# A change to a kernel

A Trainium2 kernel in raw Bass. Each change is traced through the code before it is run; then its result is given, and at the end why.

## The inputs

From the reference program:

~~~python
kernel_name = 'mk_gnn_preln_d4_gnn_r8_98f856'
~~~

The reference program's inputs, by name, type and shape:

~~~text
x: float32 [6250, 256]
src: int32 [100000]
dst: int32 [100000]
edge_type_11: int32 [100000]
L0_gnn_W_l: float32 [256, 256]
L0_gnn_W_r: float32 [256, 256]
L0_gnn_att: float32 [4, 64]
L0_gnn_bias: float32 [256]
L0_gnn_W1: float32 [256, 256]
L0_gnn_b1: float32 [256]
L0_gnn_W2: float32 [256, 256]
L0_gnn_b2: float32 [256]
L0_gnn_gamma1: float32 [256]
L0_gnn_beta1: float32 [256]
L0_gnn_gamma2: float32 [256]
L0_gnn_beta2: float32 [256]
L1_gnn_weight: float32 [256, 256]
L1_gnn_bias: float32 [256]
L1_gnn_alpha: float32 [11, 1]
L2_gnn_W1_msg: float32 [256, 256]
L2_gnn_b1_msg: float32 [256]
L2_gnn_W1_self: float32 [256, 256]
L2_gnn_b1_self: float32 [256]
L2_gnn_W2_msg: float32 [256, 256]
L2_gnn_b2_msg: float32 [256]
L2_gnn_W2_self: float32 [256, 256]
L2_gnn_b2_self: float32 [256]
L3_gnn_W_u: float32 [8, 256]
L3_gnn_b_u: float32 [8]
L3_gnn_W_v: float32 [8, 256]
~~~

## The kernel

This version passes the check below. Parts that the changes do not touch are left out, as marked.

~~~python
from contextlib import ExitStack
import numpy as np
import concourse.bass as bass
from concourse import mybir
F32 = mybir.dt.float32
I32 = mybir.dt.int32
BF16 = mybir.dt.bfloat16
ALU = mybir.AluOpType
ACT = mybir.ActivationFunctionType
AX = mybir.AxisListType
P = 128
N, D, E = (6250, 256, 100000)
NT = -(-N // P)
NP = NT * P
TAIL = N - (NT - 1) * P
ET = 784
EP = ET * P
PAIRS = ET // 2
NV = PAIRS + NT - 1
S = 2 * NV
SB = -(-S // P)
SP_ = SB * P
VP = SP_ // 2
VG = 4
NU = NV // VG
GS = 2 * VG
EG = 4
NEG = ET // EG
RG, RG0 = (6, 8)
EROWS = ET - (SB - 1) * P
HEADS0, HEADS3 = (4, 8)
WT = D + HEADS3
RELS = 11
LN_EPS = BN_EPS = 1e-05
BIG = 1e+30
GT = 7
ND = NP + P
RING = 4
CHAINS = 8
assert NV % VG == 0 and ET % 8 == 0 and NT == GT * GT and (TAIL > 0) and EROWS > 0
class Count:
    def __init__(self, sem):
        self.sem, self.base = (sem, 0)
class U:
    def __init__(self, val, c):
        self.val, self.c = (val, c)
class Turn:
    def __init__(self, val, c, total, inside):
        self.val, self.c, self.total, self.inside = val, c, total, inside
    def has(self, lag):
        return self.inside or 0 <= self.c - lag < self.total
    def at(self, lag):
        return U(self.val - lag, self.c - lag)
def turns(eng, total, body, lag, steady=None):
    first = -(-lag // body) * body
    loops = max(0, ((steady or total) - first) // body)
    if loops < 2:
        first, loops = total + lag, 0
    for v in range(first):
        yield Turn(v, v, total, False)
    if loops:
        with eng.Fori(0, loops) as i:
            for k in range(body):
                yield Turn(i * body + (first + k), first + k, total, True)
        for v in range(first + loops * body, total + lag):
            yield Turn(v, v, total, False)
def build(nc, t, out):
    with ExitStack() as top:
# ... lines 69 to 72 left out
        def sb(name, shape, dt=F32, ctx=top):
            return ctx.enter_context(nc.sbuf_tensor(own(name), shape, dt))
# ... lines 75 to 94 left out
        gidx = sb('gidx', [P, ET], I32)
        rel = sb('rel', [P, S])
        visits = sb('visits', [1, 5, VP], I32)
        node_of, pair_of, slot_of, group_of, slot0_of = (visits[0:1, k, :] for k in range(5))
        visits_by = sb('visits_by_group', [1, NEG], I32)
# ... lines 100 to 109 left out
        T0, T1, T2, T3 = (dram(f'table{i}', [NP, D]) for i in range(4))
        T4 = dram('table4', [NP, WT])
# ... lines 112 to 126 left out
        own_v, own_a, own_p = (sem(f's_own_{k}') for k in 'vap')
# ... lines 128 to 146 left out
        ring_free = [sem(f's_ring_free{b}') for b in range(RG0)]
# ... lines 148 to 150 left out
        def of_visits(eng, table, v0, regs, top):
            eng.load(regs, table[0:1, bass.ds(v0, len(regs))])
# ... lines 153 to 156 left out
        def at_tile(view, v):
            return view[:, bass.ds(v, 1), :].rearrange('p a c -> p (a c)')
# ... lines 159 to 169 left out
        with ExitStack() as ctx:
            pss = [bank(f'ps_m{i}', ctx) for i in range(2)]
            keys_i = part(A, 0, [ET]).bitcast(I32)
# ... lines 173 to 175 left out
            ers = sb('edge_rows_i', [P, SB, 3 * P], I32, ctx)
            ere = part(A, 2000, [SB, 2 * P]).bitcast(I32)
# ... lines 178 to 184 left out
            step_i = part(A, 9200, [SB]).bitcast(I32)
            et_i = part(A, 9300, [SB]).bitcast(I32)
# ... lines 187 to 193 left out
            with phase() as block:
                @block.sync
                def _(sp):
# ... lines 197 to 199 left out
                    sp.dma_start(ere[0:EROWS, SB - 1, :], t['edge_tiles'][(SB - 1) * P:ET, 0:2 * P]).then_inc(s_meta, 16)
# ... lines 201 to 225 left out
                def _(g):
                    g.memset(ident[:, :], 0.0).then_inc(own_p, 1)
                    g.wait_ge(own_p, 1)
                    g.sem_inc(own_p, -1)
# ... lines 230 to 233 left out
                    g.affine_select(out=ident[:, :], in_=ident[:, :], compare_op=ALU.not_equal, fill=1.0, base=0, pattern=[[-1, P]], channel_multiplier=1).then_inc(own_p, 1)
                    g.wait_ge(own_p, 1)
                    g.sem_inc(own_p, -1)
# ... lines 237 to 239 left out
                    top_edge = g.to_reg(ET - 1)
                    for c in range(SB):
                        g.indirect_dma_start(out=ers[:, c, :], out_offset=None, in_=t['edge_tiles'], in_offset=bass.IndirectOffsetOnAxis(ap=et_i[:, c:c + 1], axis=0), bounds_check=top_edge, oob_is_err=True).then_inc(s_tiles, 16)
# ... lines 243 to 245 left out
                def _(v):
# ... lines 247 to 301 left out
                    for c in range(SB):
                        n = min(P, ET - c * P)
                        v.wait_ge(tr_full[1], 1)
                        v.sem_inc(tr_full[1], -1)
                        v.tensor_copy(gidx[:, c * P:c * P + n], pss[1][:, 0:n])
# ... lines 307 to 311 left out
                    v.tensor_scalar(visits[0:1, 4, :], visits[0:1, 1, :], 2 * RG0 - 1, None, ALU.bitwise_and)
# ... lines 313 to 318 left out
                    v.scalar_tensor_tensor(out=visits[0:1, 2, :], in0=visits[0:1, 2, :], scalar=float(-2 * RG), in1=visits[0:1, 1, :], op0=ALU.mult, op1=ALU.add)
# ... lines 320 to 387 left out
        def ln_stats(view):
            with ExitStack() as ctx:
                st = sb('ln_parts', [P, NT, 6], F32, ctx)
                with phase() as block:
                    @block.vector
                    def _(v):
                        def stats(u):
                            v.bn_stats(st[:, bass.ds(u.val, 1), :].rearrange('p a c -> p (a c)'), at_tile(view, u.val))
# ... lines 396 to 431 left out
        def dense_loop(nsrc, ncols, wload, pre, post, mid_bias=False, nrows=0, save=None, beside=None, self_stages=(), gpsimd=None, prepare=None):
            with ExitStack() as ctx:
# ... lines 434 to 442 left out
                with phase() as block:
                    @block.sync
                    def _(sp):
# ... lines 446 to 450 left out
                        if save:
                            for g in range(GT):
                                sp.wait_ge(s_add.sem, 2 + (g + 1) * GT + s_add.base)
                                for table, view in save:
                                    sp.dma_start(table[g * GT * P:(g + 1) * GT * P, :].rearrange('(t p) c -> p t c', p=P), view[:, g * GT:(g + 1) * GT, :]).then_inc(s_st.sem, 16)
# ... lines 456 to 600 left out
        def ln_pre(view, keep=None):
            def pre(a, u, hs):
                scale, bias = (rstd[:, bass.ds(u.val, 1)], nmr[:, bass.ds(u.val, 1)])
# ... lines 604 to 611 left out
        def segment_softmax(LG, logits, heads, room, peak=None, beside=None, by_step=False):
# ... lines 613 to 624 left out
            with ExitStack() as ctx:
# ... lines 626 to 629 left out
                for h0 in range(0, heads, H):
                    mine = logits[:, :, h0:h0 + H]
                    with phase() as block:
# ... lines 633 to 698 left out
                        def _(v):
# ... lines 700 to 743 left out
                            for c in range(SB):
                                b = c % 2
                                full, free, from_ = (mid_full, src_free, psE) if by_step else (res_full, res_free, ps)
# ... lines 747 to 751 left out
                                v.sem_inc(free[b], 1)
# ... lines 753 to 878 left out
        def one_hot(v, hot, s):
            return v.tensor_scalar(hot, iota[:, :], rel[:, bass.ds(s, 1)], None, ALU.is_equal)
        def weighted_one_hot(v, hot, s, wgt):
            return v.tensor_scalar(hot, iota[:, :], rel[:, bass.ds(s, 1)], wgt[:, bass.ds(s, 1)], ALU.is_equal, ALU.mult)
        def rows_count(name, n=2):
            return [Count(sem(f's_rows_{name}{b}')) for b in range(n)]
        def add_visits(v, u, regs, acc, ps, width, nbank):
            nt = of_visits(v, node_of, u.val * VG, regs, NT - 1)
            for j in range(VG):
                v.wait_ge(step_full, 1)
                v.sem_inc(step_full, -1)
                v.wait_ge(s_add.sem, u.val * VG + (j + nbank) + s_add.base)
                dst_ = at_tile(acc, nt[j])
                v.tensor_tensor(dst_, dst_, ps[(u.c * VG + j) % nbank][:, 0:width], ALU.add).then_inc(s_add.sem, 1)
        def zero_acc(v, acc_flat, nbank):
            v.memset(acc_flat, 0.0).then_inc(own_v, 1)
            v.wait_ge(own_v, 1)
            v.sem_inc(own_v, -1)
            s_add_start(v, nbank)
        def s_add_start(v, nbank):
            v.sem_inc(s_add.sem, nbank)
        def landed_groups(sp, s_rows, used, unused, ring, keep=None, kept=None):
            behind = ring // 2
            def group(u):
                b = u.c % ring
                sp.wait_ge(s_rows[b].sem, (u.val - b) // ring * (16 * EG) + 16 * EG + s_rows[b].base)
                if keep:
                    keep(u, b)
                sp.sem_inc(s_landed.sem, 1)
            def release(u):
                b = u.c % ring
                done = sp.value_load(visits_by[0:1, bass.ds(u.val, 1)], min_val=1, max_val=NV)
                if kept:
                    kept(u, b)
                sp.wait_ge(used.sem, done + (used.base + unused))
                sp.sem_inc(ring_free[b], 1)
            for b in range(ring):
                sp.sem_inc(ring_free[b], 1)
            for t_ in turns(sp, NEG, ring, behind):
                if t_.has(0):
                    group(t_.at(0))
                if t_.has(behind):
                    release(t_.at(behind))
# ... lines 922 to 940 stand in the diff
                if fold:
                    parts = part(fold[1], 0, [2, CHAINS + 1, D])
                    total = part(fold[1], 2 * (CHAINS + 1) * D, [D])
                if own:
                    W = sb('own_weights', [P, 2, D], F32, ctx)
                    ownb = sb('own_bias', [P, D], F32, ctx)
                    h_tile = sb('own_tile', [P, D], F32, ctx)
                    hT = sb('own_T', [P, 2, P], F32, ctx)
                    psH = bank('ps_own_T', ctx)
                    psW = bank('ps_own', ctx)
                def beside(u):
                    return u.c % 2 == 0 and (not isinstance(u.val, int) or u.val // 2 < NT)
                with phase() as block:
                    @block.sync
                    def _(sp):
                        if weighted:
                            load(sp, wgt[:, :], wgt_d)
                        if fold:
                            for b in (0, 1):
                                load(sp, parts[:, b, CHAINS, :], bcast_row(fold[0]))
                        if own:
                            load(sp, W[:, :, :], kchunks(t[own[1]]))
                            load(sp, ownb[:, :], bcast_row(t[own[2]]))
                        if weighted or fold or own:
                            loaded(sp)
                            sp.sem_inc(aux_full[0], 1)
                            sp.sem_inc(aux_full[1], 1)
                        landed_groups(sp, s_rows, s_add, NB, RG)
                    @block.scalar
                    def _(a):
                        def sums_in(u):
                            b = u.c // 2 % 2
                            if beside(u):
                                a.wait_ge(src_free[b], 1)
                                a.sem_inc(src_free[b], -1)
                                a.dma_start(parts[:, b, 0:CHAINS, :], scat.rearrange('(k n) c -> n k c', k=CHAINS)[bass.ds(u.val * (P // 2), P), :, :]).then_inc(s_load[b].sem, 16)
                        def own_fill(u):
                            if beside(u):
                                a.activation(h_tile[:, :], at_tile(own[0], u.val // 2), ACT.Copy).then_inc(mid_full[0], 1)
                        def own_copyT(u):
                            if beside(u):
                                a.wait_ge(tr_full[0], 1)
                                a.sem_inc(tr_full[0], -1)
                                a.activation(hT[:, :, :].rearrange('p k n -> p (k n)'), psH[:, 0:2 * P], ACT.Copy).then_inc(lhs_full[0], 1)
                        if own:
                            for t_ in turns(a, NU, 2, 1, steady=2 * (NT - 1)):
                                if t_.has(0):
                                    own_fill(t_.at(0))
                                if t_.has(1):
                                    own_copyT(t_.at(1))
                        if fold:
                            for t_ in turns(a, 2 * NT, 4, 0):
# ... lines 993 to 999 stand in the diff
                        def multiply(u):
                            b = u.c % 2
                            slot = of_visits(te, slot_of, u.val * VG, slots, 2 * RG - 1)
                            group = of_visits(te, group_of, u.val * VG, groups, NEG)
                            te.wait_ge(hot_full[b], 1)
                            te.sem_inc(hot_full[b], -1)
                            for j in range(VG):
                                te.wait_ge(s_landed.sem, (group[j] & 255) + s_landed.base)
                                te.wait_ge(s_add.sem, u.val * VG + (j + 1) + s_add.base)
                                for k in (0, 1):
                                    x = te.matmul(ps[(u.c * VG + j) % NB][:, 0:width], hot[:, b, 2 * j + k, :], at_tile(G, slot[j] * 2 + k), start=k == 0, stop=k == 1)
                                x.then_inc(step_full, 1)
                        def own_trans(u):
                            if beside(u):
                                te.wait_ge(mid_full[0], 1)
                                te.sem_inc(mid_full[0], -1)
                                for k in (0, 1):
                                    x = te.transpose(psH[:, k * P:(k + 1) * P], h_tile[:, k * P:(k + 1) * P], ident[:, :])
                                x.then_inc(tr_full[0], 1)
                        def own_mm(u):
                            if beside(u):
                                te.wait_ge(lhs_full[0], 1)
                                te.sem_inc(lhs_full[0], -1)
                                for k in (0, 1):
                                    x = te.matmul(psW[:, 0:D], hT[:, k, :], W[:, k, :], start=k == 0, stop=k == 1)
                                x.then_inc(res_full[0], 1)
                        if own:
                            te.wait_ge(aux_full[1], 1)
                            te.sem_inc(aux_full[1], -1)
                            for t_ in turns(te, NU, 2, 0, steady=2 * (NT - 1)):
                                own_trans(t_.at(0))
                                multiply(t_.at(0))
                                own_mm(t_.at(0))
                        else:
                            if weighted:
                                te.wait_ge(aux_full[1], 1)
                                te.sem_inc(aux_full[1], -1)
                            for t_ in turns(te, NU, 2, 0):
                                multiply(t_.at(0))
                    @block.vector
                    def _(v):
                        regs = registers(v, f'nt_{name}', VG)
                        if width > D:
                            v.memset(G[:, :, D:width], 1.0).then_inc(own_v, 1)
# ... lines 1044 to 1052 left out
                        def hots(u):
                            b = u.c % 2
                            if weighted:
                                for j in range(GS):
                                    x = weighted_one_hot(v, hot[:, b, j, :], u.val * GS + j, wgt)
                            else:
                                for j in range(GS):
                                    x = one_hot(v, hot[:, b, j, :], u.val * GS + j)
# ... lines 1061 to 1083 left out
                        if fold:
                            for b in (0, 1):
                                v.sem_inc(src_free[b], 1)
                            for t_ in turns(v, NU, 4, 1, steady=2 * (NT - 1)):
                                if t_.has(0):
                                    hots(t_.at(0))
                                if t_.has(0):
                                    fold_sum(t_.at(0))
                                if t_.has(1):
                                    adds(t_.at(1))
                                if t_.has(0):
                                    fold_add(t_.at(0))
                            for b in (0, 1):
                                v.wait_ge(src_free[b], 1)
                                v.sem_inc(src_free[b], -1)
                        elif own:
                            for t_ in turns(v, NU, 2, 1, steady=2 * (NT - 1)):
                                if t_.has(0):
                                    hots(t_.at(0))
                                if t_.has(1):
                                    adds(t_.at(1))
                                if t_.has(1):
                                    own_out(t_.at(1))
                        else:
                            for t_ in turns(v, NU, 2, 1):
                                if t_.has(0):
                                    hots(t_.at(0))
                                if t_.has(1):
                                    adds(t_.at(1))
            s_add.base += NV + NB
            s_landed.base += NEG
            for b in range(RG):
                s_rows[b].base += 16 * EG * len(range(b, NEG, RG))
            if fold:
                for b in (0, 1):
                    s_load[b].base += 16 * len(range(b, NT, 2))
        def attention_fetch0(LG, attc, room):
            G = part(room, 0, [RG0 * EG, D])
            rows_by = part(room, RG0 * EG * D, [2, GS * P // 2]).bitcast(BF16)
            spread = part(room, RG0 * EG * D + GS * P, [2, GS * P])
            s_rows = rows_count('att0_', RG0)
            s_keep = [Count(sem(f's_keep{b}')) for b in range(RG0)]
# ... lines 1126 to 1131 stand in the diff
                psF = [bank(f'psF{b}', ctx) for b in (0, 1)]
                psL = [bank(f'psL{b}', ctx) for b in (0, 1)]
                with phase() as block:
                    @block.sync
                    def _(sp):
                        sp.wait_ge(ping, 1)
                        sp.sem_inc(ping, -1)
                        for h in range(HEADS0):
                            load(sp, attc[h % 2 * 64:h % 2 * 64 + 64, h // 2, h:h + 1], t['L0_gnn_att'][h:h + 1, :].rearrange('a c -> c a'), allow_slow_non_contiguous=True)
                        loaded(sp)
                        sp.sem_inc(pong, 1)
                        def keep(u, b):
                            sp.dma_start(Eb[bass.ds(u.val * 2, 2), :, :].rearrange('a p c -> p a c'), G[:, b * EG:(b + 1) * EG, :].rearrange('p (a k) c -> p a (k c)', k=2)).then_inc(s_keep[b].sem, 16)
                        def kept(u, b):
                            sp.wait_ge(s_keep[b].sem, (u.val - b) // RG0 * 16 + 16 + s_keep[b].base)
# ... lines 1147 to 1153 stand in the diff
                            if u.c % VG:
                                return
                            b = u.c // VG % 2
                            a.wait_ge(row_free[b], 1)
                            a.sem_inc(row_free[b], -1)
                            a.dma_start(rows_by[:, b, :], rrow_d[bass.ds(u.val * 2, GS), :].rearrange('(a q) e -> a (q e)', a=1).partition_broadcast(P).rearrange('p a e -> p (a e)')).then_inc(s_row_in[b], 16)
                        def copyF(u):
                            b = u.c % 2
                            a.wait_ge(mid_full[b], 1)
                            a.sem_inc(mid_full[b], -1)
                            a.activation(featT[:, b].rearrange('p k n -> p (k n)'), psF[b][:, :], ACT.Copy).then_inc(act_full[b], 1)
                        for t_ in turns(a, NV, 2 * VG, 9):
                            if t_.has(0):
                                rows_in(t_.at(0))
                            if t_.has(9):
                                copyF(t_.at(9))
                    @block.tensor
                    def _(te):
                        regs = registers(te, 'nt_att0', VG)
                        def fetch_xr(u):
                            b, ub = (u.c % 2, u.c // VG % 2)
                            if u.c % VG == 0:
                                te.wait_ge(hot_ready[ub], 1)
                                te.sem_inc(hot_ready[ub], -1)
                            nt = te.snap(regs[u.c % VG], min_val=0, max_val=NT - 1)
                            for k in (0, 1):
                                at = (u.c % VG * 2 + k) * P
                                x = te.matmul(psX[b][:, k * D:(k + 1) * D], spread[:, ub, at:at + P], at_tile(A256, nt), start=True, stop=True)
                            x.then_inc(res_full[b], 1)
                        def load_nt(u):
                            if u.c % VG == 0:
                                te.load(regs, node_of[0:1, bass.ds(u.val, VG)])
                        def transF(u):
                            b = u.c % 2
                            te.wait_ge(src_full[b], 1)
                            te.sem_inc(src_full[b], -1)
                            for k in range(4):
                                x = te.transpose(psF[b][:, k * P:(k + 1) * P], feat[:, b, k * P:(k + 1) * P], ident[:, :])
                            x.then_inc(mid_full[b], 1)
                        def logit(u):
                            b, gb = (u.c % 2, u.c // VG % 2)
                            te.wait_ge(act_full[b], 1)
                            te.sem_inc(act_full[b], -1)
# ... lines 1197 to 1217 left out
                    def _(v):
# ... lines 1219 to 1240 left out
                        def feats(u):
                            b = u.c % 2
                            if u.c % VG == 0:
                                v.load(slots, slot0_of[0:1, bass.ds(u.val, VG)])
                                v.load(groups, group_of[0:1, bass.ds(u.val, VG)])
                            slot = v.snap(slots[u.c % VG], min_val=0, max_val=2 * RG0 - 1)
# ... lines 1247 to 1250 left out
                            v.tensor_tensor(feat[:, b, :], G[:, bass.ds(slot * 2, 2), :].rearrange('p a c -> p (a c)'), psX[b][:, :], ALU.add).then_inc(own_v, 1)
# ... lines 1252 to 1257 left out
                        def logits_out(u):
# ... lines 1259 to 1263 left out
                            v.tensor_copy(LG[:, bass.ds((u.val - (VG - 1)) * 2, GS), :], psL[gb][:, 0:GS * HEADS0].rearrange('p (s h) -> p s h', h=HEADS0)).then_inc(aux_free[gb], 1)
# ... lines 1265 to 1281 left out
        def attention_sum(name, LG, heads, head_major, extras, acc, acc_flat, room):
# ... lines 1283 to 1286 left out
            Gs = part(room, LB * GS * D, [2 * GS, width])
            hot = part(room, LB * GS * D + 2 * GS * width, [2, GS, P])
            s_back_in = [sem(f's_back_in_{name}{b}') for b in range(LB)]
            back_free = [sem(f's_back_free_{name}{b}') for b in range(LB)]
            with ExitStack() as ctx:
                minus = sb('minus_rel', [P, S], F32, ctx)
                ps = [bank(f'ps_p{i}', ctx) for i in range(NB)]
                with phase() as block:
                    @block.sync
                    def _(sp):
                        pairs = registers(sp, f'pair_in_{name}', VG)
                        def back(u):
# ... lines 1299 to 1302 left out
                            for j in range(VG):
                                sp.dma_start(GL[:, b, j, :], Eb[bass.ds(pair[j], 1), :, :].rearrange('a p c -> p (a c)')).then_inc(s_back_in[b], 16)
# ... lines 1305 to 1307 left out
                    def _(a):
                        pairs = registers(a, f'pair_more_{name}', VG)
                        def more(u):
# ... lines 1311 to 1314 left out
                            for j in range(GS):
                                x = a.activation(hot[:, b, j, :], iota[:, :], ACT.Square, bias=minus[:, bass.ds(u.val * GS + j, 1)])
# ... lines 1317 to 1320 left out
                            for j in range(VG):
                                at = D
                                for table, k in [(LG, heads)] + extras:
                                    x = a.activation(Gs[:, b * GS + 2 * j:b * GS + 2 * j + 2, at:at + k], table[:, bass.ds(pair[j] * 2, 2), :], ACT.Copy)
# ... lines 1325 to 1329 left out
                    def _(te):
                        def multiply(u):
# ... lines 1332 to 1336 left out
                            for j in range(VG):
# ... lines 1338 to 1342 left out
                                for k in (0, 1):
                                    x = te.matmul(ps[(u.c * VG + j) % NB][:, 0:width], hot[:, b, 2 * j + k, :], Gs[:, b * GS + 2 * j + k, :], start=k == 0, stop=k == 1)
# ... lines 1345 to 1348 left out
                    def _(v):
# ... lines 1350 to 1359 left out
                        def scale(u):
# ... lines 1361 to 1364 left out
                            for j in range(VG):
                                w = LG[:, bass.ds(pair[j] * 2, 2), :]
                                out_ = Gs[:, b * GS + 2 * j:b * GS + 2 * j + 2, 0:D]
# ... lines 1368 to 1391 left out
        def grp(view, u, n=GT):
            return view[:, bass.ds(u.val * n, n), :]
        def column_norm(Y, gamma, beta, finish, scale_, gb, beside=None):
            with ExitStack() as ctx:
# ... lines 1396 to 1400 left out
                with phase() as block:
# ... lines 1402 to 1410 left out
                    def _(g):
                        g.memset(ones[:, 0, :], 1.0).then_inc(own_p, 1)
                        g.wait_ge(own_p, 1)
                        g.sem_inc(own_p, -1)
                        g.affine_select(out=ones[:, 1, :], in_=ones[:, 0, :], compare_op=ALU.is_ge, fill=0.0, base=TAIL - 1, pattern=[[0, P]], channel_multiplier=-1).then_inc(own_p, 1)
                        g.wait_ge(own_p, 1)
                        g.sem_inc(own_p, -1)
# ... lines 1418 to 1514 left out
        def scatter_pass(SUP, room, table):
            Q = 4
            NQ = S // Q
            RB = 4
# ... lines 1519 to 1528 left out
            with ExitStack() as ctx:
# ... lines 1530 to 1533 left out
                idx = sb('idx', [P, RB, Q], I32, ctx)
# ... lines 1535 to 1538 left out
                with phase() as block:
                    @block.sync
                    def _(sp):
# ... lines 1542 to 1545 left out
                        for g in range(GT):
                            sp.dma_start(table[g * GT * P:(g + 1) * GT * P, :].rearrange('(t p) c -> p t c', p=P), SUP[:, g * GT:(g + 1) * GT, :]).then_inc(s_st.sem, 16)
                            s_st.base += 16
                        def rows_in(u):
# ... lines 1550 to 1552 left out
                            sp.dma_start(srow[:, b * Q:(b + 1) * Q, :].rearrange('p q e -> p (q e)'), srcrow_d[bass.ds(u.val * Q, Q), :].rearrange('(a q) e -> a (q e)', a=1).partition_broadcast(P).rearrange('p a e -> p (a e)')).then_inc(s_load[b].sem, 16)
# ... lines 1554 to 1557 left out
                    def _(g):
                        g.memset(lower, 1.0).then_inc(own_p, 1)
                        g.wait_ge(own_p, 1)
                        g.sem_inc(own_p, -1)
                        g.iota(dump_row[:, :], [[0, 1]], base=NP, channel_multiplier=1, allow_small_or_imprecise_dtypes=True)
                        g.iota(start[:, :], [[ND, CHAINS]], base=0, channel_multiplier=0, allow_small_or_imprecise_dtypes=True)
                        g.affine_select(out=lower, in_=lower, compare_op=ALU.is_gt, fill=0.0, base=0, pattern=[[-1, P]], channel_multiplier=1).then_inc(own_p, 1)
                        g.wait_ge(own_p, 1)
                        g.sem_inc(own_p, -1)
# ... lines 1567 to 1570 left out
                        def scatter(u):
                            b, half = (u.c % RB, u.c % 2)
# ... lines 1573 to 1576 left out
                            for j in range(Q):
                                k = half * Q + j
                                if not isinstance(u.val, int) or u.val >= 2:
                                    g.wait_ge(s_scat[k].sem, (u.val - half) * (16 // 2) + s_scat[k].base)
                                g.reg_add(bound, nought, CHAINS * ND - 1)
                                g.indirect_dma_start(out=scat, out_offset=bass.IndirectOffsetOnAxis(ap=idx[:, b, j:j + 1], axis=0), in_=sums[:, b, j, :], in_offset=None, bounds_check=bound, oob_is_err=True, compute_op=ALU.add).then_inc(s_scat[k].sem, 16)
                        def landed(u):
                            b, half = (u.c % RB, u.c % 2)
                            if isinstance(u.val, int) and u.val >= NQ - 2:
                                for k in range(half * Q, half * Q + Q):
# ... lines 1587 to 1668 left out
                    def _(v):
# ... lines 1670 to 1672 left out
                        v.sem_inc(aux_full[1], -1)
                        v.tensor_tensor(row.rearrange('p (n k) -> p n k', k=CHAINS), source.rearrange('p (n k) -> p n k', k=CHAINS), start[:, :].unsqueeze(1).to_broadcast([P, S // CHAINS, CHAINS]), ALU.add)
                        v.tensor_scalar(away, source, -1.0, dump_row[:, 0:1], ALU.mult, ALU.add).then_inc(own_v, 1)
                        v.wait_ge(own_v, 1)
                        v.sem_inc(own_v, -1)
                        def marks(u):
                            b, rb = (u.c % 2, u.c % RB)
                            v.wait_ge(hot_free[b], 1)
                            v.sem_inc(hot_free[b], -1)
                            src = [source[:, bass.ds(u.val * Q + j, 1)] for j in range(Q)]
                            steps = bass.ds(u.val * Q, Q)
                            for j in range(Q):
                                weighted_one_hot(v, hot[:, b * Q + j, :], u.val * Q + j, wgt)
                            v.wait_ge(s_load[b].sem, (u.val - b) * (16 // 2) + 16 + s_load[b].base)
                            for j in range(Q):
                                x = v.scalar_tensor_tensor(out=marked[:, j, :], in0=srow[:, b * Q + j, :], scalar=src[j], in1=lower, op0=ALU.is_equal, op1=ALU.mult, accum_out=earlier[:, b, j:j + 1])
                            x.then_inc(own_v, 1)
                            for j in range(Q):
                                x = v.tensor_scalar(same[:, b * Q + j, :], srow[:, b * Q + j, :], src[j], None, ALU.is_equal)
                            x.then_inc(hot_full[b], 1)
                            v.wait_ge(own_v, 1)
                            v.sem_inc(own_v, -1)
                            v.scalar_tensor_tensor(out=earlier[:, b, :], in0=earlier[:, b, :], scalar=0.0, in1=away[:, steps], op0=ALU.is_gt, op1=ALU.mult).then_inc(own_v, 1)
                            v.wait_ge(own_v, 1)
                            v.sem_inc(own_v, -1)
                            v.wait_ge(slot_kept[rb], 1)
                            v.sem_inc(slot_kept[rb], -1)
                            v.tensor_tensor(idx[:, rb, :], earlier[:, b, :], row[:, steps], ALU.add).then_inc(idx_full[rb], 1)
                        for t_ in turns(v, NQ, RB, 0):
                            marks(t_.at(0))
            for b in (0, 1):
                s_load[b].base += 16 * NQ // 2
        def attention_fetch3(LG, SV, rows_room, T_room):
            R3 = 6
            NG3 = ET // GS
            AHEAD = 13
            G = part(rows_room, 0, [R3 * GS, WT])
            rows_by = part(T_room, 0, [2, GS * P // 2]).bitcast(BF16)
            spread = part(T_room, 2 * GS * P, [2, GS * P])
            s_rows = rows_count('att3_', R3)
            s_row_in = [sem(f's_row_in3{b}') for b in (0, 1)]
            row_free = [sem(f's_row_free3{b}') for b in (0, 1)]
            kept3 = [Count(sem(f's_kept3{b}')) for b in range(R3)]
# ... lines 1716 to 1721 stand in the diff
                    def _(sp):
                        def keep(u):
                            b = u.c % R3
                            sp.wait_ge(s_rows[b].sem, (u.val - b) // R3 * (16 * GS) + 16 * GS + s_rows[b].base)
                            for j in range(VG):
                                sp.dma_start(Eb[bass.ds(u.val * VG + j, 1), :, :].rearrange('a p (s c) -> p (a s) c', c=D), G[:, b * GS + 2 * j:b * GS + 2 * j + 2, 0:D]).then_inc(kept3[b].sem, 16)
                        def release(u):
                            b = u.c % R3
                            sp.wait_ge(kept3[b].sem, (u.val - b) // R3 * (16 * VG) + 16 * VG + kept3[b].base)
                            sp.wait_ge(read3[b], 1)
                            sp.sem_inc(read3[b], -1)
                            sp.sem_inc(free3[b], 1)
                        for b in range(R3):
                            sp.sem_inc(free3[b], 1)
                        behind = R3 // 2
                        for t_ in turns(sp, NG3, R3, behind):
                            if t_.has(0):
                                keep(t_.at(0))
                            if t_.has(behind):
                                release(t_.at(behind))
                        for b in range(R3):
                            sp.wait_ge(free3[b], 1)
# ... lines 1744 to 1750 stand in the diff
                            b = u.c % 2
                            a.wait_ge(row_free[b], 1)
                            a.sem_inc(row_free[b], -1)
                            a.dma_start(rows_by[:, b, :], rrow_d[bass.ds(u.val * GS, GS), :].rearrange('(a q) e -> a (q e)', a=1).partition_broadcast(P).rearrange('p a e -> p (a e)')).then_inc(s_row_in[b], 16)
                        for t_ in turns(a, NU, 2, 0):
                            rows_in(t_.at(0))
                    @block.tensor
                    def _(te):
                        regs = registers(te, 'nt_att3', VG)
                        def scores(u):
                            b = u.c % 2
                            nt = of_visits(te, node_of, u.val * VG, regs, NT - 1)
                            te.wait_ge(hot_full[b], 1)
                            te.sem_inc(hot_full[b], -1)
                            te.wait_ge(res_free[b], 1)
                            te.sem_inc(res_free[b], -1)
                            for j in range(GS):
                                x = te.matmul(psS[b][:, j * HEADS3:(j + 1) * HEADS3], spread[:, b, j * P:(j + 1) * P], at_tile(SV, nt[j // 2]), start=True, stop=True)
                            x.then_inc(res_full[b], 1)
                        for t_ in turns(te, NU, 2, 0):
                            scores(t_.at(0))
                    @block.vector
                    def _(v):
                        pairs = registers(v, 'pair_att3', VG)
                        v.memset(LG[:, :, :], 0.0).then_inc(own_v, 1)
                        v.wait_ge(own_v, 1)
                        v.sem_inc(own_v, -1)
                        for b in (0, 1):
                            v.sem_inc(res_free[b], 1)
                            v.sem_inc(row_free[b], 1)
                        def hots(u):
                            b = u.c % 2
                            v.wait_ge(s_row_in[b], 16)
                            v.sem_inc(s_row_in[b], -16)
                            v.tensor_scalar(spread[:, b, :], rows_by[:, b, :], lane_no[:, 0:1], None, ALU.is_equal).then_inc(hot_full[b], 1)
                        def scores_in(u):
                            b = u.c % 2
                            pair = of_visits(v, pair_of, u.val * VG, pairs, PAIRS - 1)
                            v.wait_ge(res_full[b], 1)
                            v.sem_inc(res_full[b], -1)
                            v.sem_inc(row_free[b], 1)
                            for j in range(VG):
                                x = LG[:, bass.ds(pair[j] * 2, 2), :]
# ... lines 1794 to 1797 left out
                        def logits(u):
                            gb = u.c % R3
                            x = LG[:, bass.ds(u.val * GS, GS), :]
                            v.wait_ge(s_rows[gb].sem, (u.val - gb) // R3 * (16 * GS) + 16 * GS + s_rows[gb].base)
                            v.tensor_tensor(x, x, G[:, gb * GS:(gb + 1) * GS, D:WT], ALU.add).then_inc(own_v, 1)
# ... lines 1803 to 1811 left out
                        steady = (NU - first) // R3 * R3
                        with v.Fori(0, steady // R3) as i:
                            for k in range(R3):
                                hots(U(i * R3 + (first + k), first + k))
                                scores_in(U(i * R3 + (first + k - 1), first + k - 1))
                                logits(U(i * R3 + k, k))
# ... lines 1818 to 1840 left out
        with ExitStack() as ctx:
# ... lines 1842 to 1866 left out
            dense_loop(1, 2 * D, w0, ln_pre(B256, H0), post0, nrows=2, save=[(T0, XL)], beside=lambda a: zero_sums(a, range(0, 3)), self_stages=(self_leak, self_sum, self_logit), gpsimd=self_weigh)
        with ExitStack() as L0:
# ... lines 1869 to 1876 left out
            with ExitStack() as ctx:
                xl = part(A, 0, [GT, D])
                sm = [sb(f'small{k}', [P, GT, HEADS0], F32, ctx) for k in range(4)]
                with phase() as block:
                    @block.sync
                    def _(sp):
                        def group(u):
                            sp.wait_ge(src_free[0], 1)
                            sp.sem_inc(src_free[0], -1)
                            sp.dma_start(xl[:, :, :], T0[bass.ds(u.val * (GT * P), GT * P), :].rearrange('(t p) c -> p t c', p=P)).then_inc(s_load[0].sem, 16)
# ... lines 1887 to 1901 left out
                    def _(v):
                        v.sem_inc(src_free[0], 1)
                        def join(u):
                            acc = ACCB[:, bass.ds(u.val * GT, GT), :]
                            wsum, peak, hit = (acc[:, :, D:D + 4], acc[:, :, D + 4:D + 8], acc[:, :, D + 8:D + 9])
                            e, s_, x2, x3 = (k[:, :, :] for k in sm)
                            sl = SL[:, bass.ds(u.val * GT, GT), :]
# ... lines 1909 to 1946 left out
                            wide = [P, GT, HEADS0, D // HEADS0]
                            rows_ = acc[:, :, 0:D]
                            v.tensor_tensor(heads_of(rows_), heads_of(rows_), e.unsqueeze(3).to_broadcast(wide), ALU.mult).then_inc(own_v, 1)
# ... lines 1950 to 1952 left out
                            v.tensor_tensor(heads_of(xl[:, :, :]), heads_of(xl[:, :, :]), s_.unsqueeze(3).to_broadcast(wide), ALU.mult).then_inc(own_v, 1)
# ... lines 1954 to 1997 left out
        dense_loop(1, D, w_ffn, copy_pre, post_ffn, mid_bias=True, nrows=1, prepare=(norm_mult, norm_shift))
# ... lines 1999 to 2018 left out
        with phase() as block:
            @block.scalar
            def _(a):
                def norm(u):
                    x = a.activation(at_tile(A256, u.val), at_tile(B256, u.val), ACT.Relu, bias=nmr[:, bass.ds(u.val, 1)], scale=rstd[:, bass.ds(u.val, 1)])
# ... lines 2024 to 2043 left out
        def sums_pre(acc):
            def pre(a, u, hs):
                return a.activation(hs[:, 0, :], acc[:, bass.ds(u.val, 1), 0:D].rearrange('p a c -> p (a c)'), ACT.Copy)
            return pre
        def post_conv1(v, u, ps, rows):
            y = at_tile(A256, u.val)
            dg = ACC1[:, bass.ds(u.val, 1), D:D + 1].rearrange('p a c -> p (a c)')
            v.tensor_copy(deg[:, bass.ds(u.val, 1)], dg)
# ... lines 2052 to 2058 left out
        dense_loop(1, D, conv_weights(1), sums_pre(ACC1), post_conv1, nrows=1, save=[(T3, A256)])
        plain_pass('l2b', T3, C256, C[:, 0:NT * D], D, False, own=(A256, 'L2_gnn_W2_self', 'L2_gnn_b2_self'))
        def post_conv2(v, u, ps, rows):
# ... lines 2062 to 2065 left out
            v.scalar_tensor_tensor(out=x, in0=rows[:, 0, :], scalar=deg[:, bass.ds(u.val, 1)], in1=x, op0=ALU.mult, op1=ALU.add).then_inc(own_v, 1)
# ... lines 2067 to 2069 left out
        dense_loop(1, D, conv_weights(2), sums_pre(C256), post_conv2, nrows=1)
        ln_stats(B256)
        H4 = tiles(A, WT)
        with ExitStack() as L3:
# ... lines 2074 to 2078 left out
            def pre_uv(a, u, hs):
                scale, bias = (rstd[:, bass.ds(u.val, 1)], nmr[:, bass.ds(u.val, 1)])
                a.activation(H4[:, bass.ds(u.val, 1), 0:D].rearrange('p a c -> p (a c)'), at_tile(B256, u.val), ACT.Relu, bias=bias, scale=scale)
                return a.activation(hs[:, 0, :], at_tile(B256, u.val), ACT.Relu, bias=bias, scale=scale)
            def post_uv(v, u, ps, rows):
                v.tensor_tensor(H4[:, bass.ds(u.val, 1), D:WT].rearrange('p a c -> p (a c)'), ps[:, 0:HEADS3], rows[:, 0, 0:HEADS3], ALU.add)
                return v.tensor_copy(at_tile(SV, u.val), ps[:, HEADS3:2 * HEADS3])
            dense_loop(1, 2 * HEADS3, w_uv, pre_uv, post_uv, nrows=1, save=[(T4, H4)])
# ... lines 2087 to 2090 left out
            with ExitStack() as ctx:
                rd = sb('denominators', [P, GT, HEADS3], F32, ctx)
                with phase() as block:
                    @block.vector
                    def _(v):
                        def final(u):
                            acc = ACC3[:, bass.ds(u.val * GT, GT), :]
# ... lines 2098 to 2131 left out
def kernel(**inputs):
    import concourse.bacc as bacc
    from concourse.bass_utils import run_bass_kernel_spmd as run
# ... lines 2135 to 2143 left out
    dst = np.pad(np.asarray(inputs["dst"]), (0, pad), constant_values=N).reshape(ET, P)
    src = np.pad(np.asarray(inputs["src"]), (0, pad)).reshape(ET, P)
    typ = np.pad(np.asarray(inputs["edge_type_11"]), (0, pad), constant_values=RELS).reshape(ET, P)
    give("edge_tiles", np.concatenate([dst, src, typ], axis=1))
    give("dst_last", dst[:, P - 1])
    give("W_uv", np.concatenate([np.asarray(inputs["L3_gnn_W_u"]).T, np.asarray(inputs["L3_gnn_W_v"]).T], axis=1))
# ... lines 2150 to 2153 left out
~~~

## The check

Each version is built for the chip and then run in the instruction-level simulator with its race detector on. The run must end, and the outputs must be finite and agree with the reference within bounds. A version can fail by a data race, a semaphore race, a deadlock, NaN or inf, wrong values, a read of memory that it has not written, or a refusal by the build. The simulator fills memory that was never written with NaN and refuses most reads of bytes that still belong to an earlier tile.

## Change 1, to the kernel above

~~~diff
--- before.py
+++ after.py
@@ -922,19 +922,35 @@
             for b in range(ring):
                 sp.wait_ge(ring_free[b], 1)
                 sp.sem_inc(ring_free[b], -1)
-        def gather(g, table, rows_of, s_rows, ring, per, free):
-            for n in range(ET // per):
-                b = n % ring
-                g.wait_ge(free[b], 1)
-                g.sem_inc(free[b], -1)
-                for j in range(per):
-                    column = n * per + j
-                    g.indirect_dma_start(out=rows_of(b * per + j), out_offset=None, in_=table, in_offset=bass.IndirectOffsetOnAxis(ap=gidx[:, column:column + 1], axis=0)).then_inc(s_rows[b].sem, 16)
+        def gather(g, table, rows_of, s_rows, ring, per, free, idx):
+            wide = 2 * per
+            steps = ET // wide
+            def bring(u):
+                at = u.c % ring * wide
+                g.tensor_copy(idx[:, at:at + wide], gidx[:, bass.ds(u.val * wide, wide)]).then_inc(own_p, 1)
+            def fetch(u):
+                at = u.c % ring * wide
+                for half in (0, 1):
+                    b = (2 * u.c + half) % ring
+                    g.wait_ge(free[b], 1)
+                    g.sem_inc(free[b], -1)
+                    for j in range(per):
+                        column = at + half * per + j
+                        g.indirect_dma_start(out=rows_of(b * per + j), out_offset=None, in_=table, in_offset=bass.IndirectOffsetOnAxis(ap=idx[:, column:column + 1], axis=0)).then_inc(s_rows[b].sem, 16)
+            for t_ in turns(g, steps, ring, 1):
+                if t_.has(1):
+                    g.wait_ge(own_p, 1)
+                    g.sem_inc(own_p, -1)
+                if t_.has(0):
+                    bring(t_.at(0))
+                if t_.has(1):
+                    fetch(t_.at(1))
         def plain_pass(name, table, acc, acc_flat, width, weighted, fold=None, own=None):
             NB = 4
             s_rows = rows_count(name, RG)
             with ExitStack() as ctx:
                 G = sb('rows_in', [P, RG * EG, width], F32, ctx)
+                idx = sb('gather_rows', [P, 2 * RG * EG], I32, ctx)
                 hot = sb('hot', [P, 2, GS, P], F32, ctx)
                 wgt = sb('step_weights', [P, S], F32, ctx) if weighted else None
                 ps = [bank(f'ps_p{i}', ctx) for i in range(NB)]
@@ -993,7 +1009,7 @@
                                 sums_in(t_.at(0))
                     @block.gpsimd
                     def _(g):
-                        gather(g, table, lambda k: G[:, k, 0:D], s_rows, RG, EG, ring_free)
+                        gather(g, table, lambda k: G[:, k, 0:D], s_rows, RG, EG, ring_free, idx)
                     @block.tensor
                     def _(te):
                         slots, groups = registers(te, f'slot_{name}', VG), registers(te, f'group_{name}', VG)
@@ -1126,6 +1142,7 @@
             s_row_in = [sem(f's_row_in{b}') for b in (0, 1)]
             row_free = [sem(f's_row_free{b}') for b in (0, 1)]
             with ExitStack() as ctx:
+                idx = sb('gather_rows', [P, 2 * RG0 * EG], I32, ctx)
                 feat = sb('feat', [P, 2, 2 * D], F32, ctx)
                 featT = sb('featT', [P, 2, 4, P], F32, ctx)
                 psX = [bank(f'psX{b}', ctx) for b in (0, 1)]
@@ -1147,7 +1164,7 @@
                         landed_groups(sp, s_rows, s_used, 0, RG0, keep, kept)
                     @block.gpsimd
                     def _(g):
-                        gather(g, T0, lambda k: G[:, k, :], s_rows, RG0, EG, ring_free)
+                        gather(g, T0, lambda k: G[:, k, :], s_rows, RG0, EG, ring_free, idx)
                     @block.scalar
                     def _(a):
                         def rows_in(u):
@@ -1716,6 +1733,7 @@
             free3 = [sem(f's_slot_free3{b}') for b in range(R3)]
             read3 = [sem(f's_slot_read3{b}') for b in range(R3)]
             with ExitStack() as ctx:
+                idx = sb('gather_rows', [P, 2 * R3 * GS], I32, ctx)
                 psS = [bank(f'psS{b}', ctx) for b in (0, 1)]
                 with phase() as block:
                     @block.sync
@@ -1744,7 +1762,7 @@
                             sp.sem_inc(free3[b], -1)
                     @block.gpsimd
                     def _(g):
-                        gather(g, T4, lambda k: G[:, k, :], s_rows, R3, GS, free3)
+                        gather(g, T4, lambda k: G[:, k, :], s_rows, R3, GS, free3, idx)
                     @block.scalar
                     def _(a):
                         def rows_in(u):
~~~

### Trace

1. Hunks in the diff's order.
   - `gather` gains `idx`. It now runs over `turns(g, steps, ring, 1)`, copies `2 * per` columns of `gidx` into a slot of `idx` (`bring`, `own_p` +1), and one turn later issues two groups of indirect DMAs from that slot (`fetch`; `free[b]`, `s_rows[b]`).
   - `plain_pass` gains `idx` [128, 48] I32 and passes it on.
   - `attention_fetch0` gains `idx` [128, 64] and passes it on.
   - `attention_fetch3` gains `idx` [128, 96] and passes it on.
   No PSUM bank, semaphore or DRAM tensor is added.

2. Trip counts. ET = 784. With per = EG = 4, wide = 8 and steps = 98. With per = GS = 8, wide = 16 and steps = 49. Both divide exactly, giving 196 groups (NEG = 784/4 = 196) and 98 groups (NG3 = 784/8 = 98), so no group is lost.
   `turns` with lag 1 and body = ring gives `first` = ring.
   - Ring 6, 98 steps: loops = 92 // 6 = 15, tail turns 96, 97, 98.
   - Ring 8, 98 steps: loops = 90 // 8 = 11, tail turns 96, 97, 98.
   - Ring 6, 49 steps: loops = 43 // 6 = 7, tail turns 48, 49.
   Each step has one `bring` and one `fetch`.

3. Does the slot arithmetic inside the loop agree with the real step number? `val = i * body + (first + k)` and `c = first + k`, so val ≡ c modulo ring. For `fetch` at lag 1 and k = 0 with ring 6, c = 5: `at` = 5 * 8 = 40, and b = (10 + half) % 6 = 4, 5. The first loop trip has val = 5, groups 10 and 11, and 10 % 6 = 4: equal. On the second trip val = 11, groups 22 and 23, 22 % 6 = 4: equal. For ring 8, c = 7: b = 14 % 8 = 6, and val = 15 gives 30 % 8 = 6. The banks agree with `b = u.c % ring` in `landed_groups`.
   The largest columns are 40 + 8 = 48, 56 + 8 = 64 and 80 + 16 = 96, each the width allocated. The last read of `gidx` is 97 * 8 + 8 = 784, or 48 * 16 + 16 = 784: within [P, ET].

4. Does `fetch` read `idx` before the copy has landed? At turn t the order is `g.wait_ge(own_p, 1)`, `g.sem_inc(own_p, -1)`, then `bring(t)`, then `fetch(t-1)`. Turn 0: `has(1)` is false as 0 <= -1 fails; `bring(0)` raises `own_p` to 1. Turn 1: the wait is met by `bring(0)` alone, the value returns to 0, `bring(1)` is issued, and `fetch(0)` reads slot 0. In the loop `has` is true throughout. Last turn 98: the wait takes `bring(97)`, there is no new `bring`, and `fetch(97)` runs.
   The Trainium skill states that consecutive Pool instructions are no barrier between the Q7 cores and that a wait on the producer's completion semaphore belongs between two of them where the second reads partitions that a different core wrote in the first. The `own_p` increment sits on the copy, and the wait precedes the DMAs that use its slot, so that requirement is met.

5. Can two increments of `own_p` meet one wait? `bring(t)` is issued by the same sequencer only after the wait for `bring(t-1)` and the decrement. At most one increment is outstanding, and the value ends at 0. Other printed users of `own_p` pair increment, wait and decrement, and stand in other phases. Nothing else in these gpsimd blocks uses it.

6. Write after read on a slot: may `bring(u)` overwrite columns that the DMAs of `fetch(u - ring)` still read? The copy is issued after `fetch(u-2)`, whose last group is 2u - 3. That group waited on `free` for group 2u - 3 - ring. The old slot holds groups 2u - 2·ring and 2u - 2·ring + 1.
   For ring 6, u = 6: slot 0 held groups 0 and 1; `fetch(4)` issued groups 8 and 9, which needed groups 2 and 3 released, so groups 0 and 1 were released earlier, when groups 6 and 7 were issued. For ring 8, u = 8: old groups 0 and 1; `fetch(6)` issued 12 and 13, needing 4 and 5. In general the need is 2u - 2·ring + 1 <= 2u - 3 - ring, or ring >= 4, which holds.

7. Does such a release prove that the DMA finished? In `landed_groups`, `group(u)` waits for `s_rows[b]` at `16 * EG` more per round, which is the full count of four DMAs, before `release(u)` on the same sync sequencer raises `ring_free[b]`. In `attention_fetch3`, `keep` waits for `16 * GS` on `s_rows[b]`, eight DMAs, and `release` later raises `free3[b]`. The Trainium skill says that only the full increment means all data has landed. The chain DMA, sync wait, `free` increment, gpsimd wait, `bring` orders the overwrite.

8. Deadlock? The order of `free` waits is group 0, 1, 2, ... as before. `bring` waits for nothing but the earlier `bring`, so the lag holds nothing back beyond a short copy. `release(n)` comes after group n + ring/2 has landed. Group n + ring, which needs that release, is issued after group n + ring/2, so there is no cycle. The total number of groups per bank is unchanged, so the closing `sp.wait_ge(ring_free[b], 1)` and `free3` waits still balance, as do the bases of `s_rows`.

9. Legality of operands. `tensor_copy` on gpsimd, SBUF to SBUF, I32 to I32, offset from the loop register: no PSUM operand. Even through an fp32 path, row numbers below 6272 are exact. `idx[:, column:column + 1]` is a [128, 1] I32 offset like `idx[:, b, j:j + 1]` in `scatter_pass`, and its column is a constant. Indirect DMAs inside `turns` loops also stand in `scatter_pass`. `gidx` is allocated at the top, filled by `v.tensor_copy(gidx[...])` in the first phase, and only read afterwards. The race with VectorE over the shared port costs time only.

10. Names and space. `sb` passes names through `own(name)`; `hot` and `rows_in` already repeat over calls of `plain_pass`, so a repeated `gather_rows` meets the same treatment. The parameter `own` of `plain_pass` does not reach the closure in `sb`. Growth per partition is 192, 256 and 384 bytes. The total cannot be formed, since lines 75 to 94 and 100 to 109 are left out; the large tiles leave a margin that looks modest.

11. Weighing. The riskiest new access is the overwrite of an `idx` slot by `bring(u)` while earlier indirect DMAs might read it; `g.wait_ge(free[b], 1)` in `fetch(u-2)`, backed by `sp.wait_ge(s_rows[b].sem, ...)`, closes it. No printed line leads to a fault. The residual risk is space in a pass whose total is not visible. The forecast is a pass.

Verdict before the run: it passes the check (chance of passing: 86 in 100).

### Result

The version passed the check. It also gave the right result on a Trainium2 chip.

## Why change 1 passed

A near version failed with a data race:

~~~text
RaceCondition: Single-core race (core 0)
WRITE(gather_rows) without proper synchronization with prior op READ(gather_rows) that updates s_rows_att0_0 to 16, but this WRITE only waited on s_rows_att0_0 >= 0.
Prior Instruction I-2114 :  PL DMACopy out=[dt.float32@regionB_set:[[12985, 128], [1, 256]]] in=[dt.float32@table0_set:[[256, 6272], [1, 256]], dt.int32@gather_rows_set:[[16, 128], [1, 1]], R[Pool_last_index_2112]] queue=qPoolDynamic mode=Copy oob_is_err=True cce_op=AluOpType.bypass single_packet=False ant_dge_precooked=False  update:S[s_rows_att0_0]+=16
[cut]
~~~

From that version to this one:

~~~diff
--- before.py
+++ after.py
@@ -1,4 +1,3 @@
 from contextlib import ExitStack
-import math
 import numpy as np
 import concourse.bass as bass
@@ -928,8 +927,8 @@
             steps = ET // wide
             def bring(u):
-                at = u.c % 2 * wide
+                at = u.c % ring * wide
                 g.tensor_copy(idx[:, at:at + wide], gidx[:, bass.ds(u.val * wide, wide)]).then_inc(own_p, 1)
             def fetch(u):
-                at = u.c % 2 * wide
+                at = u.c % ring * wide
                 for half in (0, 1):
                     b = (2 * u.c + half) % ring
@@ -939,5 +938,5 @@
                         column = at + half * per + j
                         g.indirect_dma_start(out=rows_of(b * per + j), out_offset=None, in_=table, in_offset=bass.IndirectOffsetOnAxis(ap=idx[:, column:column + 1], axis=0)).then_inc(s_rows[b].sem, 16)
-            for t_ in turns(g, steps, math.lcm(2, ring // 2), 1):
+            for t_ in turns(g, steps, ring, 1):
                 if t_.has(1):
                     g.wait_ge(own_p, 1)
@@ -952,5 +951,5 @@
             with ExitStack() as ctx:
                 G = sb('rows_in', [P, RG * EG, width], F32, ctx)
-                idx = sb('gather_rows', [P, 4 * EG], I32, ctx)
+                idx = sb('gather_rows', [P, 2 * RG * EG], I32, ctx)
                 hot = sb('hot', [P, 2, GS, P], F32, ctx)
                 wgt = sb('step_weights', [P, S], F32, ctx) if weighted else None
@@ -1144,5 +1143,5 @@
             row_free = [sem(f's_row_free{b}') for b in (0, 1)]
             with ExitStack() as ctx:
-                idx = sb('gather_rows', [P, 4 * EG], I32, ctx)
+                idx = sb('gather_rows', [P, 2 * RG0 * EG], I32, ctx)
                 feat = sb('feat', [P, 2, 2 * D], F32, ctx)
                 featT = sb('featT', [P, 2, 4, P], F32, ctx)
@@ -1735,5 +1734,5 @@
             read3 = [sem(f's_slot_read3{b}') for b in range(R3)]
             with ExitStack() as ctx:
-                idx = sb('gather_rows', [P, 4 * GS], I32, ctx)
+                idx = sb('gather_rows', [P, 2 * R3 * GS], I32, ctx)
                 psS = [bank(f'psS{b}', ctx) for b in (0, 1)]
                 with phase() as block:
~~~

The riskiest place is `bring(u)`, which rewrites an `idx` slot whose columns earlier indirect DMAs take as row numbers. Pool issues those DMAs without waiting for them, so issue order alone does not free the slot.

With `at = u.c % ring * wide`, the slot written by `bring(u)` last served groups 2u-2·ring and 2u-2·ring+1. Before it, `fetch(u-2)` passed `g.wait_ge(free[b], 1)` for groups 2u-4 and 2u-3, which needs groups up to 2u-3-ring released. That covers the old slot when ring is at least 4; the rings are 6 and 8. A release follows the sync engine's wait on `s_rows[b]` for the full 16 per DMA. The Trainium skill's DMA page says only the full count means the data landed.

The near version used `at = u.c % 2 * wide`. Its `bring(u)` rewrote the slot of groups 2u-4 and 2u-3, just issued. The message shows this: a DMA reading `gather_rows` with row pitch 16 (`4 * EG`) updates `s_rows_att0_0` to 16, and the write had only waited for >= 0. The writing instruction is not printed; it is likely `bring(2)` against group 0. The rule that a slot's reads must be ordered before its rewrite comes from the message.

The trace in hindsight. Steps 6 and 7 decided it: step 6 derived ring >= 4, and step 7 tied each release to the full count. The recount agrees: for ring 6, `bring(6)` follows groups 8 and 9, so groups 2 and 3 are released and slot 0's groups 0 and 1 are too; for ring 8, groups 12 and 13 need 4 and 5.

Step 10 rested on left-out lines for names and space, and its "a margin that looks modest" was a guess; the pass settles both, since the build accepted the kernel. In step 9, the claim about `scatter_pass` rests on loop lines left out.

To carry over. When a copy stages row numbers for indirect DMAs in rotating slots, find the last completion-backed wait before each overwrite and check that it covers every DMA that read that slot.
